# A change to a kernel

A Trainium2 kernel in raw Bass. Each change is traced through the code before it is run; then its result is given, and at the end why.

## The inputs

From the reference program:

~~~python
kernel_name = 'mk_prb_d1_jaxref_r8_cccf64'
_drawn_inputs = setup_inputs
def setup_inputs(seed: int=0):
    np.random.seed(seed)
    _w = jnp.asarray
    def _L0_attn_setup():
        import jax, jax.numpy as jnp
        import numpy as np
        HIDDEN = 256
        NUM_HEADS = 16
        Q_A_RANK = 192
        KV_A_RANK = 64
        Q_NOPE = 128
        Q_ROPE = 64
        Q_HEAD = Q_NOPE + Q_ROPE
        V_HEAD = 128
        K_PE = Q_ROPE
        ROPE_THETA = 10000.0
        ROPE_SCALE = 1.0
        EPS = 1e-06
        def rms_norm(x, w):
            var = jnp.mean(jnp.square(x), axis=-1, keepdims=True)
            return x * jax.lax.rsqrt(var + EPS) * w
        def rotate_half(x):
            x1, x2 = jnp.split(x, 2, axis=-1)
            return jnp.concatenate([-x2, x1], axis=-1)
        def apply_rotary(x, cos, sin):
            return x * cos + rotate_half(x) * sin
        key = jax.random.key(seed)
        ks = jax.random.split(key, 9)
        def init(k, shape):
            fan_in = shape[0]
            return (jax.random.normal(k, shape, dtype=jnp.float32) / np.sqrt(fan_in)).astype(jnp.float32)
        B, S = (2, 256)
        return {'h': jax.random.normal(ks[0], (B, S, HIDDEN), dtype=jnp.float32), 'w_q_a': init(ks[1], (HIDDEN, Q_A_RANK)), 'g_q_a': jnp.ones((Q_A_RANK,), dtype=jnp.float32), 'w_q_b': init(ks[2], (Q_A_RANK, NUM_HEADS * Q_HEAD)), 'w_kv_a': init(ks[3], (HIDDEN, KV_A_RANK + K_PE)), 'g_kv_a': jnp.ones((KV_A_RANK,), dtype=jnp.float32), 'w_kv_b': init(ks[4], (KV_A_RANK, NUM_HEADS * (Q_NOPE + V_HEAD))), 'w_o': init(ks[5], (NUM_HEADS * V_HEAD, HIDDEN))}
    _L0_attn_in = _L0_attn_setup()
    def _L0_ffn_setup():
        import jax, jax.numpy as jnp
        import numpy as np
        B, S, H = (2, 128, 256)
        E, K, F = (64, 8, 96)
        CAP = 64
        key = jax.random.key(seed)
        k1, k2, k3, k4, k5 = jax.random.split(key, 5)
        scale_h = 1.0 / np.sqrt(H)
        scale_f = 1.0 / np.sqrt(F)
        return {'hidden_states': jax.random.normal(k1, (B, S, H), jnp.float32), 'router_w': jax.random.normal(k2, (E, H), jnp.float32) * scale_h, 'w_gate': jax.random.normal(k3, (E, H, F), jnp.float32) * scale_h, 'w_up': jax.random.normal(k4, (E, H, F), jnp.float32) * scale_h, 'w_down': jax.random.normal(k5, (E, F, H), jnp.float32) * scale_f}
    _L0_ffn_in = _L0_ffn_setup()
    _d = {'L0_attn_h': _L0_attn_in['h'], 'L0_attn_w_q_a': _L0_attn_in['w_q_a'], 'L0_attn_g_q_a': _L0_attn_in['g_q_a'], 'L0_attn_w_q_b': _L0_attn_in['w_q_b'], 'L0_attn_w_kv_a': _L0_attn_in['w_kv_a'], 'L0_attn_g_kv_a': _L0_attn_in['g_kv_a'], 'L0_attn_w_kv_b': _L0_attn_in['w_kv_b'], 'L0_attn_w_o': _L0_attn_in['w_o'], 'L0_ffn_router_w': _L0_ffn_in['router_w'], 'L0_ffn_w_gate': _L0_ffn_in['w_gate'], 'L0_ffn_w_up': _L0_ffn_in['w_up'], 'L0_ffn_w_down': _L0_ffn_in['w_down']}
    _x0 = _d['L0_attn_h']
    _d['L0_attn_h'] = jax.random.normal(jax.random.fold_in(jax.random.key(seed), 1), (4, 512, 256), dtype=_x0.dtype)
    del _x0
    return _d
def setup_inputs(seed=0):
    import zlib
    import numpy as np
    out = dict(_drawn_inputs(seed))
    spreads = {'L0_attn_g_q_a': (1.0, 0.2), 'L0_attn_g_kv_a': (1.0, 0.2)}
    factors = {}
    for name, (base, spread) in spreads.items():
        noise = np.random.default_rng([zlib.crc32(name.encode()), seed]).standard_normal(out[name].shape)
        drawn = base * np.exp(spread * noise) if base else spread * noise
        out[name] = jnp.asarray(drawn.astype(out[name].dtype))
    for name, factor in factors.items():
        out[name] = (out[name] * factor).astype(out[name].dtype)
    return out
~~~

## The kernel

This version passes the check below. Parts that the changes do not touch are left out, as marked.

~~~python
from contextlib import ExitStack
import concourse.bass as bass
from concourse import mybir
ALU = mybir.AluOpType
ACT = mybir.ActivationFunctionType
AX = mybir.AxisListType
F32 = mybir.dt.float32
F16 = mybir.dt.float16
BF16 = mybir.dt.bfloat16
U32 = mybir.dt.uint32
P = 128
B, S, H = 4, 512, 256
T = B * S
NH, NOPE, ROPE, VD = 16, 128, 64, 128
RQ, RK = 192, 64
E, TOPK, F, CAP = 64, 8, 96, 64
NB = T // P
QB = S // P
HP = NH // 2
NC = H // P
SCALE = float((NOPE + ROPE) ** -0.5)
LN_EPS, RMS_EPS = 1e-5, 1e-6
W_KV, W_RT, W_W = RQ, RQ + RK + ROPE, RQ + RK + ROPE + E
A_DUP, A_KV, A_PE, A_RT, A_W = RQ, RQ + 64, RQ + 64 + RK, RQ + 64 + RK + ROPE, RQ + 64 + RK + ROPE + E
R_WT, R_W = H, H + E
MROWS = T + CAP
C_COS, C_SIN, C_ID, C_KEY, C_OFF, C_SLOT, C_MASK, C_W = 0, 256, 512, 640, 656, 658, 659, 787
QT = 32
NT = S // QT
TORDER = [[4 * i + n for i in (3, 0, 2, 1) for n in range(4)]]
TORDER += [[t for n in range(NT // 2) for t in (NT - 1 - n, n)]] * (B - 1)
UNITS = B * NT * 2
DVE_NORM = (12, 13, 14, 15)
def pair_of(hd):
    return hd // 8 * 4 + hd % 2 * 2 + hd // 4 % 2
HORDER = sorted(range(NH), key=lambda hd: (pair_of(hd), hd))
PAIRS = E // 2
ROUNDS = 9
QORDER = (1, 2, 0, 3)
HEADS_BEFORE = [0, 0, 1, 2, 3, 4, 5, 6, 8, 9, 10, 11, 12, 13, 15, NH, NH]
TOP_STEPS = [9, 11, 13, 14, 16, 17, 23, 25, 26, 28, 29, 31, 33, 36, 39, 41, 44, 47]
def heads_at(j):
    return range(HEADS_BEFORE[j], HEADS_BEFORE[j + 1])
def place(i):
    return QORDER[i // 16], i % 16
def table():
    import numpy as np
    c = np.zeros((P, C_W), np.float32)
    pos = np.arange(S, dtype=np.float32)
    inv = (1.0 / np.float32(10000.0) ** (np.arange(0, ROPE, 2, dtype=np.float32) / np.float32(ROPE))).astype(np.float32)
    ang = (pos[:, None] * inv[None, :]).astype(np.float32)
    cos, sin = np.cos(ang).astype(np.float32), np.sin(ang).astype(np.float32)
    for i in range(QB):
        rows = slice(i * P, (i + 1) * P)
        c[:, C_COS + i * 64:C_COS + (i + 1) * 64] = np.concatenate([cos[rows], cos[rows]], 1)
        c[:, C_SIN + i * 64:C_SIN + (i + 1) * 64] = np.concatenate([-sin[rows], sin[rows]], 1)
    p = np.arange(P)
    c[:, C_ID:C_ID + P] = np.eye(P)
    c[:, C_KEY:C_KEY + NB] = T - (p[:, None] + P * np.arange(NB)[None, :])
    c[:, C_OFF + 1] = np.where(p < CAP, 0, MROWS)
    c[:, C_SLOT] = p % CAP
    c[:, C_MASK:C_MASK + P] = np.where(p[None, :] > p[:, None] % QT, -1e30, 0.0)
    return c
def mla_moe_kernel(nc, h, w_q_a, g_q_a, w_q_b, w_kv_a, g_kv_a, w_kv_b, w_o, router_w, w_gate, w_up,
                   w_down, consts, out):
    x_d = h.rearrange("b (i p) n -> p (b i) n", p=P)
    out_d = out.rearrange("b (i p) n -> p (b i) n", p=P)
    rows_d = nc.dram_tensor("token_rows", [T + CAP, R_W], F32, kind="Internal").ap()
    first_d = nc.dram_tensor("first_tokens", [E, CAP], F32, kind="Internal").ap()
    moe_d = nc.dram_tensor("moe_sums", [2 * MROWS, H], F32, kind="Internal").ap()
    with ExitStack() as ctx:
        def sb(name, shape, dt):
            return ctx.enter_context(nc.sbuf_tensor(name, shape, dt))
        def sem(name):
            return ctx.enter_context(nc.semaphore(name))
        qreg = sb("queries", [P, B * HP * 2 * 2 * S], F16)
        Q = qreg[:, :].rearrange("p (b t c l n) -> p b t c l n", b=B, t=NT, c=2, l=2)
        QW = qreg[:, :].rearrange("p (b t c l k m q) -> p b t c l k m q", b=B, t=NT, c=2, l=2, k=4, m=2)
        OUTS = qreg[:, :].rearrange("p (r i h l w q) -> p r i h l w q", r=B, i=QB, h=2, l=2, w=HP)
        KT = sb("keys_t", [P, 2, T], F16)
        V = sb("values", [P, NB, RK], F32)
        WVO = sb("w_values_out", [P, 2, HP, H], F16)
        cst = sb("constants", [P, C_MASK], F32)
        ident = cst[:, C_ID:C_ID + P]
        identb = sb("identity_bf16", [P, P], BF16)
        maskb = sb("causal_mask", [P, P], BF16)
        KM = sb("first_of_halves", [P, 8 * ROUNDS + CAP], F32)
        EIGHT = sb("eight_keys", [P, 8], F32)
        K64 = sb("first_of_all", [E, CAP], F32)
        KX = sb("first_by_slot", [P, PAIRS], F32)
        ROWNO = sb("slot_rows", [P, PAIRS], F32)
        EMPTY = sb("slot_empty", [P, PAIRS], F32)
        small = sb("small", [P, 64], F32)
        early = qreg[:, :].bitcast(F32)
        at = [0]
        def room(n):
            a = early[:, at[0]:at[0] + n]
            at[0] += n
            return a
# ... lines 100 to 103 left out
        WKV = room(NH * 256).rearrange("p (h n) -> p h n", h=NH)
        WO = room(NH * H).rearrange("p (h n) -> p h n", h=NH)
        AL = room(NB * A_W).rearrange("p (j n) -> p j n", n=A_W)
        wa_at = at[0]
        WA = room(NC * W_W).rearrange("p (c n) -> p c n", c=NC)
# ... lines 109 to 124 left out
        WT = [KT[:, n, :].bitcast(F32)[:, 0:320] for n in range(2)]
        LR, SEL, EX = (x_sb.rearrange("p j n -> p (j n)")[:, i * NB * E:(i + 1) * NB * E]
                            .rearrange("p (j e) -> p j e", e=E) for i in range(3))
        SELK = SEL.rearrange("p (j a) e -> p j a e", a=2)
        assert wa_at + NC * W_W + H >= wa_at + T // 2 and wa_at >= 3 * HP * 2 * S
        KEYT = early[:, wa_at:wa_at + T // 2]
        assert TOPK == 8 and CAP % 8 == 0 and 8 * ROUNDS >= CAP
        ROPA, ROPB = ([xnT[:, 0, S * g + 256 * n:S * g + 256 * n + 256].rearrange("p (j e) -> p j e", e=E)
                       for g in range(QB)] for n in range(2))
        KHL = [xnT[:, 1, S * g:S * g + S].bitcast(F16).rearrange("p (l j n) -> p l j n", l=2, n=P) for g in range(QB)]
# ... lines 135 to 137 left out
        WCOL = [wcol[:, n:n + 1] for n in range(2)]
        idx = sb("indices", [P, 8], U32)
        at[0] = 0
        def lot(n):
            a = work[:, at[0]:at[0] + n]
            at[0] += n
            return a
        WC0 = lot(2 * NH * P // 2).bitcast(F16).rearrange("p (l n) -> p l n", l=2)
        WC1 = lot(NH * P // 2).bitcast(F16)
        QA = lot(4 * T // 2).bitcast(F16).rearrange("p (l j c t) -> p l j c t", l=2, c=2, t=P)
        QAH = [work[:, at[0] + 512 * g:at[0] + 512 * g + 512] for g in range(2)]
        QAH += [x_sb.rearrange("p j n -> p (j n)")[:, 3 * NB * E + 512 * g:3 * NB * E + 512 * g + 512] for g in range(2)]
        QAH = [a.bitcast(F16).rearrange("p (n t) -> p n t", n=4) for a in QAH]
        QAL = AL[:, :, 0:P].bitcast(F16)
        QR = [lot(512).rearrange("p (h n) -> p h n", h=4) for _ in range(2)]
        RT = [lot(256).rearrange("p (h n) -> p h n", h=4) for _ in range(2)]
        rows_at = at[0]
        ROWS = lot(NB * R_W).rearrange("p (j n) -> p j n", n=R_W)
        at[0] = 0
        PR = [lot(2 * S).rearrange("p (s k) -> p s k", s=2) for _ in range(4)]
        PT = lot(2 * 2 * S).rearrange("p (c s k) -> p c s k", c=2, s=2)
        XB = [xb0[:, :], lot(R_W)]
        Y = [lot(H) for _ in range(2)]
        XBT = lot(H).rearrange("p (c n) -> p c n", c=NC)
        EG, GR, HM = (lot(F) for _ in range(3))
        HMT = lot(P)
# ... lines 164 to 169 left out
        WGU = []
        WD = []
# ... lines 172 to 175 left out
        MA, MB, XR = (lot(NB * H).rearrange("p (j n) -> p j n", n=H) for _ in range(3))
# ... lines 177 to 179 left out
        bank = ctx.enter_context(nc.psum_tensor("psum", [P, 8, 512], F32))
# ... lines 181 to 218 left out
        def unit(g):
            b, v, c = g // (2 * NT), g // 2 % NT, g % 2
            return b, TORDER[b][v], c
        def keys(t):
            return QT * (t + 1)
        def blocks(t):
            return t // 4 + 1
        def normed_by_dve(g):
            return sum(unit(n)[1] in DVE_NORM for n in range(g + 1))
        def heads(a, n=NH):
            return a.rearrange("p (h n) -> p h n", h=n)
        def after(eng, semaphore, value):
            if not isinstance(value, int) or value > 0:
                eng.wait_ge(semaphore, value)
        def one(i):
            return bass.ds(i, 1)
        @block.sync
        def _(sp):
            def load_x(g):
                sp.dma_start(x_sb[:, 4 * g:4 * g + 4, :], x_d[:, 4 * g:4 * g + 4, :]).then_inc(s_x[g], 16)
            def load_heads(h):
                a = slice(8 * h, 8 * h + 8)
                sp.dma_start(WQ0[:, a, :].rearrange("p h n -> p (h n)"), w_q_b[0:P, 8 * RQ * h:8 * RQ * h + 8 * RQ])\
                    .then_inc(s_whead[h], 16)
                sp.dma_start(WQ1[0:RQ - P, a, :].rearrange("p h n -> p (h n)"),
                             w_q_b[P:RQ, 8 * RQ * h:8 * RQ * h + 8 * RQ]).then_inc(s_whead[h], 16)
                sp.dma_start(WKV[0:RK, a, :].rearrange("p h n -> p (h n)"), w_kv_b[:, 2048 * h:2048 * h + 2048])\
                    .then_inc(s_whead[h], 16)
            def load_out(h):
                a = slice(8 * h, 8 * h + 8)
                sp.dma_start(WO[:, a, :], w_o.rearrange("(h v) n -> v h n", v=VD)[:, a, :]).then_inc(s_wo[h], 16)
# ... lines 250 to 266 left out
            def keys_across(g):
                for l, semaphore in ((0, s_khi), (1, s_klo)):
                    sp.wait_ge(semaphore, 2 * g + 2)
                    sp.dma_start_transpose(KT[:, l, g * S:(g + 1) * S].rearrange("p (j t) -> p j t", t=P),
                                           KHL[g][:, l, :, :].rearrange("p j n -> p (j n)")).then_inc(s_ktd, 16)
            def queries_across(g):
                a = slice(4 * g, 4 * g + 4)
                sp.wait_ge(s_qahi, 4 * g + 4)
                sp.dma_start_transpose(QA[:, 0, a, :, :].rearrange("p j c t -> p (j c) t"),
                                       QAH[g].rearrange("p n t -> p (n t)")).then_inc(s_qad[g], 16)
                for j in range(4 * g, 4 * g + 4):
                    sp.wait_ge(s_qalo, j + 1)
                    sp.dma_start_transpose(QA[:, 1, j, :, :], QAL[:, j, :]).then_inc(s_qad[g], 16)
# ... lines 280 to 288 left out
            def slot_weights(k, n, p):
                sp.wait_ge(s_xb[k], n * 16)
                for e in range(2):
                    r = slice(e * CAP, (e + 1) * CAP)
                    sp.dma_start(WCOL[k][r, :], XB[k][r, bass.ds(p * 2 + (R_WT + e), 1)],
                                 allow_slow_non_contiguous=True).then_inc(s_wc[k], 16)
            def load_weights(q, p):
                for g, w in enumerate((w_gate, w_up)):
                    sp.dma_start(WGU[q][:, :, g, :],
                                 w[bass.ds(p * 2, 2), :, :].rearrange("e (p c) f -> p e (c f)", c=NC))\
                        .then_inc(s_w[q], 16)
                sp.dma_start(WD[q][0:F, :, :], w_down[bass.ds(p * 2, 2), :, :].rearrange("e f n -> f e n"))\
                    .then_inc(s_w[q], 16)
# ... lines 302 to 329 left out
            for b in range(B):
                j = slice(b * QB, b * QB + QB)
                sp.dma_start(XR[:, j, :], x_d[:, j, :]).then_inc(s_bl[b], 16)
            sp.wait_ge(s_add, 16 * PAIRS)
            moe_v = [moe_d[a * MROWS:a * MROWS + T, :].rearrange("(j p) n -> p j n", p=P) for a in range(2)]
            for b in range(B):
# ... lines 336 to 343 left out
        def _(pool):
# ... lines 345 to 357 left out
                    pool.wait_ge(s_ropk, 3 * g + 3)
                    pool.tensor_tensor(ROPA[g], ROPA[g], ROPB[g], ALU.add).then_inc(s_kr, 1)
            def key_low(g, part):
                a = slice(4 * g, 4 * g + 4)
                pool.wait_ge(s_khi, 2 * g + part + 1)
                x, n = ((V[:, a, :], slice(0, RK)), (ROPA[g], slice(RK, P)))[part]
                pool.tensor_tensor(KHL[g][:, 1, :, n], x, KHL[g][:, 0, :, n], ALU.subtract).then_inc(s_klo, 1)
            def token_keys(n):
                pool.wait_ge(s_sel, n + 1)
                pool.tensor_tensor(SELK[:, :, n, :], SELK[:, :, n, :], cst[:, C_KEY + 8 * n:C_KEY + 8 * n + 8].unsqueeze(2)
                                   .broadcast_to([P, 8, E]), ALU.mult).then_inc(s_selk, 1)
            pool.wait_ge(s_cst, 32)
            for g in range(3):
                for part in range(4):
                    key_rope(g, part)
                if g > 0:
                    for part in range(2):
                        key_low(g - 1, part)
                if g == 2:
                    token_keys(0)
            def fetch(q, p):
                pool.wait_ge(s_no, p + 1)
                after(pool, s_y, p - 1)
                pool.indirect_dma_start(XB[q % 2], None, rows_d,
                                        bass.IndirectOffsetOnAxis(idx[:, 2 * q:2 * q + 1], 0),
                                        bounds_check=T + CAP - 1).then_inc(s_xb[q % 2], 16)
            def norm(g):
                _, t, _ = unit(g)
                pool.wait_ge(s_rin, g + 1)
                for s in range(1 if t in DVE_NORM else 2):
                    x = PR[g % 4][:, s, 0:keys(t)]
                    pool.tensor_scalar(x, x, rinv[:, g % 4, s:s + 1], 1.0, ALU.mult, ALU.mult).then_inc(s_nrm[s], 1)
            def add_rows(q, p):
                pool.wait_ge(s_y, p + 1)
                after(pool, s_add, p * 16)
                pool.indirect_dma_start(moe_d, bass.IndirectOffsetOnAxis(idx[:, 2 * q + 1:2 * q + 2], 0), Y[q % 2], None,
                                        bounds_check=2 * MROWS - 1, compute_op=ALU.add).then_inc(s_add, 16)
            def rope(g, m):
                i = (m // 4) % QB
                qr = QR[m % 4][:, :, 64:P]
                pool.wait_ge(s_nope, g + 1)
                cos = cst[:, C_COS + i * 64:C_COS + (i + 1) * 64].unsqueeze(1).broadcast_to([P, 4, ROPE])
                pool.tensor_tensor(qr, qr, cos, ALU.mult).then_inc(s_cos, 1)
                pool.wait_ge(s_cos, g + 1)
                pool.tensor_tensor(qr, qr, RT[m % 4], ALU.add).then_inc(s_rope, 1)
            for i in range(4 * NB):
                if i == 4:
                    token_keys(1)
                if i in (8, 11, 14, 17):
                    key_rope(3, i // 3 - 2)
                if i in (20, 22):
                    key_low(2, i // 2 - 10)
                if i in (28, 29):
                    key_low(3, i - 28)
                if i == 4 * NB - 1:
                    pool.wait_ge(s_rowsd, 48)
                    fetch(0, 0)
                rope(i, i % 16)
            norm(0)
            pool.wait_ge(s_qt, 4 * NB)
            fetch(1, 1)
            pool.wait_ge(s_moe0, 16)
            for p in range(PAIRS):
                g = 4 * p
                norm(g + 1)
                norm(g + 2)
                if 0 < p < PAIRS - 1:
                    fetch((p + 1) % 4, p + 1)
                norm(g + 3)
                if p > 0:
                    add_rows((p - 1) % 4, p - 1)
                if p + 1 < PAIRS:
                    norm(g + 4)
            add_rows((PAIRS - 1) % 4, PAIRS - 1)
            def base(j):
                pool.wait_ge(s_bl[j // QB], 48)
                pool.tensor_tensor(MA[:, j, :], MA[:, j, :], MB[:, j, :], ALU.add).then_inc(s_moe, 1)
                pool.wait_ge(s_moe, j + 1)
                pool.tensor_tensor(XR[:, j, :], XR[:, j, :], MA[:, j, :], ALU.add).then_inc(s_base, 1)
            for j in range(NB):
                base(j)
        @block.scalar
        def _(act):
            act.dma_start(rt_row[0:E, :], router_w).then_inc(s_wa, 16)
            wqa = w_q_a.rearrange("(c p) n -> p c n", p=P)
            act.dma_start(WA[:, :, 0:RQ], wqa).then_inc(s_wa, 16)
            act.dma_start(WA[:, :, W_KV:W_RT], w_kv_a.rearrange("(c p) n -> p c n", p=P)).then_inc(s_wa, 16)
            act.wait_ge(s_warm, 1)
            act.activation(small[:, 40:41], small[:, 40:41], ACT.Sqrt)
            act.dma_start(gq[:, 0:1], g_q_a[0:P].unsqueeze(1)).then_inc(s_g, 16)
            act.dma_start(gq[0:RQ - P, 1:2], g_q_a[P:RQ].unsqueeze(1)).then_inc(s_g, 16)
            for n in range(2):
                act.dma_start(gk[64 * n:64 * n + 64, :], g_kv_a.unsqueeze(1)).then_inc(s_g, 16)
            def root(g):
                act.wait_ge(s_var, g + 1)
                act.activation(sd[:, 4 * g:4 * g + 4], ve[:, 4 * g:4 * g + 4], ACT.Sqrt).then_inc(s_sd, 1)
            root(0)
            act.wait_ge(s_rt, 1)
            act.wait_ge(s_wa, 48)
            act.activation(WA[:, :, W_RT:W_W], bank[:, 2, 0:2 * E].rearrange("p (c e) -> p c e", c=NC), ACT.Copy)\
                .then_inc(s_rte, 1)
            def xt_out(g):
                for c in range(NC):
                    act.wait_ge(s_xt, g * NC + c + 1)
                    act.activation(xnT[:, c, g * S:(g + 1) * S], bank[:, c, :], ACT.Copy).then_inc(s_xte, 1)
            def first_out(j):
                act.wait_ge(s_a, j + 1)
                act.activation(AL[:, j, 0:RQ], bank[:, 2 + j % 2, 0:RQ], ACT.Copy)
                act.activation(AL[:, j, A_DUP:A_W], bank[:, 2 + j % 2, P:W_W], ACT.Copy).then_inc(s_al, 1)
                act.wait_ge(s_al, j + 1)
                if j >= 1:
                    act.wait_ge(s_ssq, j)
                act.activation(sq_junk, AL[:, j, 0:RQ], ACT.Square, accum_out=ssq[:, 0, j:j + 1]).then_inc(s_ssq, 1)
            def wt_out(hd):
                act.wait_ge(s_wt, hd + 1)
                after(act, s_vo, hd - 1)
                act.activation(WT[hd % 2], bank[:, 4 + hd % 2, 0:320], ACT.Copy).then_inc(s_wte, 1)
            def heads_high(hd):
                if hd % 2 == 1:
                    n = hd // 2
                    act.wait_ge(s_vo, hd + 1)
                    act.activation(WVO[:, 0, n, :], bank[:, 6, 0:H], ACT.Copy, scale=gk).then_inc(s_hivo, 1)
                if hd % 4 == 3:
                    r = hd // 4
                    a = slice(8 * (r // 2) + r % 2, 8 * (r // 2) + 8, 2)
                    act.wait_ge(s_cb, 4)
                    act.activation(heads(WC0[:, 0, :])[:, a, 0:64], heads(bank[:, 7, 0:256], 4), ACT.Copy,
                                   scale=gs[:, 0:1]).then_inc(s_hic, 1)
                    act.activation(heads(WC1)[0:64, a, 0:64], heads(bank[0:64, 7, 256:512], 4), ACT.Copy,
                                   scale=gs[0:64, 1:2]).then_inc(s_hic, 1)
            def scale_root(g):
                act.wait_ge(s_rv, 2 * g + 2)
                act.activation(rsd[:, :, 4 * g:4 * g + 4], rv[:, :, 4 * g:4 * g + 4], ACT.Sqrt).then_inc(s_rsd, 1)
            def qa_high(j):
                act.wait_ge(s_rr, j // 4 + 1)
                if j == 8:
                    act.wait_ge(s_xn, QB)
                act.activation(QAH[j // 4][:, j % 4, :], AL[:, j, 0:A_KV], ACT.Copy, scale=rr[:, 0, j:j + 1])\
                    .then_inc(s_qahi, 1)
            def keys_high(g):
                act.wait_ge(s_v, 4 * g + 4)
                act.activation(KHL[g][:, 0, :, 0:RK], V[:, 4 * g:4 * g + 4, :], ACT.Copy).then_inc(s_khi, 1)
                act.wait_ge(s_kr, g + 1)
                act.activation(KHL[g][:, 0, :, RK:P], ROPA[g], ACT.Copy).then_inc(s_khi, 1)
# ... lines 502 to 535 left out
            def four_heads(g, m):
                act.wait_ge(s_ropa, g + 1)
                after(act, s_qt, g - 3)
                act.activation(QR[m % 4].rearrange("p h n -> p (h n)"), bank[:, m % 4, :], ACT.Copy).then_inc(s_nope, 1)
            def q_high(g, b, m):
                act.wait_ge(s_qt, g + 1)
                n, i = m % 4, m // 4
                act.activation(QW[:, b, 4 * i:4 * i + 4, n // 2, 0, :, n % 2, :],
                               bank[:, 4 + n, :].rearrange("p (k t q) -> p t k q", k=4, t=4), ACT.Copy).then_inc(s_qhi, 1)
            def keys_by_expert():
                for n in range(2):
                    act.wait_ge(s_selt, n + 1)
                    act.activation(KEYT[:, n * S:(n + 1) * S], bank[:, 6 + n, :], ACT.Copy).then_inc(s_key, 1)
            def shares_exp(j):
                act.wait_ge(s_nm, j // 8 + 1)
                act.activation(EX[:, j, :], AL[:, j, A_RT:A_W], ACT.Exp, bias=nm8[:, j:j + 1],
                               accum_out=den[:, 0, j:j + 1]).then_inc(s_ex, 1)
            def shares_out(j):
                act.wait_ge(s_den, 1)
                act.activation(EX[:, j, :], EX[:, j, :], ACT.Copy, scale=den[:, 2, j:j + 1]).then_inc(s_rowsw, 1)
# ... lines 556 to 565 left out
                        keys_high(2)
                    if 2 <= i < 18:
                        shares_exp(i - 2)
                    if i in (13, 16, 19, 21):
                        qa_high((13, 16, 19, 21).index(i) + 12)
                    if 22 <= i < 30:
                        shares_out(2 * i - 44)
                        shares_out(2 * i - 43)
                    if i == 24:
                        keys_high(3)
                    if i == 4 * NB - 1:
                        act.wait_ge(s_proj, 4 * NB)
                        exps(0)
                    if m == 0 and b == 2:
                        act.wait_ge(s_qad[0], 80)
                        act.wait_ge(s_qad[1], 80)
                    if m == 0 and b == 0:
                        act.wait_ge(s_ktd, 128)
                        act.wait_ge(s_rowsd, 48)
                        for g in (2, 3):
                            act.wait_ge(s_qad[g], 80)
                    if m == 0 and b == 3:
                        act.wait_ge(s_moe0, 16)
                        act.wait_ge(s_tk, 3 * ROUNDS)
                    q_high(i, b, m)
            def exps(g):
                _, t, _ = unit(g)
                n = blocks(t) * P
                act.wait_ge(s_max, g + 1)
                for s in range(2):
                    ins = act.activation(PR[g % 4][:, s, 0:n], bank[:, 2 * (g % 2) + s, 0:n], ACT.Exp,
                                         bias=nmax[:, g % 4, s:s + 1], accum_out=sums[:, g % 4, s:s + 1])
                ins.then_inc(s_exp, 1)
            def pt_out(g):
                _, t, c = unit(g)
                n = blocks(t) * P
                act.wait_ge(s_pt[1], g + 1)
                act.activation(PT[:, c, 1, 0:n], bank[:, 5, 0:n], ACT.Copy).then_inc(s_pte[1], 1)
            def o_high(v):
                b, t, _ = unit(2 * v)
                act.wait_ge(s_pv, v + 1)
                act.activation(OUTS[:, b // 2, t // 4, b % 2, 0, :, t % 4 * QT:(t % 4 + 1) * QT], heads(bank[:, 6, 0:2 * P], HP),
                               ACT.Copy).then_inc(s_ohi, 1)
            def experts(g):
                f = g % 4
                if f == 0:
                    act.wait_ge(s_f, g + 1)
                    act.activation(XBT.rearrange("p c n -> p (c n)"), bank[:, 7, 0:H], ACT.Copy).then_inc(s_xbt, 1)
                if f == 1:
                    act.wait_ge(s_f, g + 1)
                    act.activation(EG, bank[:, 7, 0:F], ACT.Tanh, scale=0.5).then_inc(s_eg, 1)
                if f == 2:
                    act.wait_ge(s_f, g + 1)
                    act.activation(HMT[0:F, :], bank[0:F, 7, 0:P], ACT.Copy).then_inc(s_hmt, 1)
            four_heads(0, 0)
            four_heads(1, 1)
            queries()
            exps(1)
            act.wait_ge(s_qt, 4 * NB)
            for p in range(PAIRS):
                g, more = 4 * p, p + 1 < PAIRS
                exps(g + 2)
                pt_out(g)
                experts(g)
                if p > 0:
                    o_high(2 * p - 1)
                pt_out(g + 1)
                exps(g + 3)
                experts(g + 1)
                if more:
                    exps(g + 4)
                o_high(2 * p)
                pt_out(g + 2)
                experts(g + 2)
                pt_out(g + 3)
                if more:
                    exps(g + 5)
            o_high(UNITS // 2 - 1)
        @block.vector
        def _(dve):
            step = [0]
            def link(ins):
                step[0] += 1
                ins.then_inc(s_dv, 1)
                dve.wait_ge(s_dv, step[0])
            def statistics(g):
                dve.wait_ge(s_x[g], 16)
                for j in range(4 * g, 4 * g + 4):
                    ins = dve.bn_stats(bn6[:, j, :], x_sb[:, j, :])
                link(ins)
                for j in range(4 * g, 4 * g + 4):
                    ins = dve.bn_aggr(mv[:, j, :], bn6[:, j, :])
                link(ins)
                dve.tensor_scalar(ve[:, 4 * g:4 * g + 4], mv[:, 4 * g:4 * g + 4, 1], LN_EPS, None, ALU.add)\
                    .then_inc(s_var, 1)
            def rsqrt(y, root, v, t):
                link(dve.reciprocal(y, root))
                link(dve.tensor_tensor(t, y, y, ALU.mult))
                link(dve.tensor_tensor(t, t, v, ALU.mult))
                link(dve.tensor_scalar(t, t, -0.5, 1.5, ALU.mult, ALU.add))
                return dve.tensor_tensor(y, y, t, ALU.mult)
            def normalise(g):
                dve.wait_ge(s_sd, g + 1)
                a = slice(4 * g, 4 * g + 4)
                link(rsqrt(rs[:, a], sd[:, a], ve[:, a], nt[:, a]))
                for j in range(4 * g, 4 * g + 4):
                    ins = dve.tensor_scalar(ROWS[:, j, 0:H], x_sb[:, j, :], mv[:, j, 0:1], rs[:, j:j + 1],
                                            ALU.subtract, ALU.mult)
                ins.then_inc(s_xn, 1)
            for g in range(2):
                statistics(g)
                normalise(g)
            dve.wait_ge(s_cst, 32)
            dve.tensor_copy(identb[:, :], ident).then_inc(s_cb, 1)
            dve.tensor_copy(maskb[:, :], late_c[:, 0:P]).then_inc(s_cb, 1)
            dve.wait_ge(s_g, 64)
            dve.tensor_scalar(gs[:, 0:1], gq[:, 0:1], SCALE, None, ALU.mult).then_inc(s_cb, 1)
            dve.tensor_scalar(gs[0:64, 1:2], gq[0:64, 1:2], SCALE, None, ALU.mult).then_inc(s_cb, 1)
            def key_weights(h):
                a = slice(8 * h, 8 * h + 8)
                dve.wait_ge(s_whead[h], 48)
                dve.tensor_scalar(WKV[0:RK, a, 0:NOPE], WKV[0:RK, a, 0:NOPE], gk[0:RK, :], None, ALU.mult).then_inc(s_wk, 1)
            def router_max(j):
                dve.wait_ge(s_al, j + 1)
                dve.max(M8[:, j, :], AL[:, j, A_RT:A_W]).then_inc(s_m8, 1)
                after(dve, s_ssk, j)
                dve.tensor_tensor_reduce(out=kv_junk, in0=AL[:, j, A_KV:A_PE], in1=AL[:, j, A_KV:A_PE], scale=1.0,
                                         scalar=0.0, op0=ALU.mult, op1=ALU.add, accum_out=ssq[:, 1, j:j + 1])\
                    .then_inc(s_ssk, 1)
            def variances(g):
                a = slice(4 * g, 4 * g + 4)
                dve.wait_ge(s_ssq, 4 * g + 4)
                dve.wait_ge(s_ssk, 4 * g + 4)
                dve.tensor_scalar(rv[:, 0, a], ssq[:, 0, a], 1.0 / RQ, RMS_EPS, ALU.mult, ALU.add).then_inc(s_rv, 1)
                dve.tensor_scalar(rv[:, 1, a], ssq[:, 1, a], 1.0 / RK, RMS_EPS, ALU.mult, ALU.add).then_inc(s_rv, 1)
            def scales(g):
                a = slice(4 * g, 4 * g + 4)
                dve.wait_ge(s_rsd, g + 1)
                rsqrt(rr[:, :, a], rsd[:, :, a], rv[:, :, a], rt[:, :, a]).then_inc(s_rr, 1)
                dve.wait_ge(s_rr, g + 1)
                for j in range(4 * g, 4 * g + 4):
                    dve.tensor_scalar(V[:, j, :], AL[:, j, A_KV:A_PE], rr[:, 1, j:j + 1], None, ALU.mult).then_inc(s_v, 1)
            def qa_low(j):
                dve.wait_ge(s_qahi, j + 1)
                low_scaled(QAL[:, j, :], AL[:, j, 0:A_KV], rr[:, 0, j:j + 1], QAH[j // 4][:, j % 4, :]).then_inc(s_qalo, 1)
            def below_max(n):
                a = slice(8 * n, 8 * n + 8)
                dve.wait_ge(s_m8, 8 * n + 8)
                dve.tensor_scalar(nm8[:, a], M8[:, a, 0], -1.0, None, ALU.mult).then_inc(s_nm, 1)
            def without_best(g):
                dve.wait_ge(s_m8, 4 * g + 4)
                for j in range(4 * g, 4 * g + 4):
                    ins = dve.match_replace(LR[:, j, :], M8[:, j, :], AL[:, j, A_RT:A_W], -3e38)
                link(ins)
            def chosen(n):
                a = slice(8 * n, 8 * n + 8)
                dve.tensor_tensor(SELK[:, :, n, :], LR[:, a, :], AL[:, a, A_RT:A_W], ALU.not_equal).then_inc(s_sel, 1)
            def low_scaled(dst, src, scale, high):
                return dve.scalar_tensor_tensor(out=dst, in0=src, scalar=scale, in1=high, op0=ALU.mult,
                                                op1=ALU.subtract)
# ... lines 726 to 738 left out
            def rope_low(n):
                dve.wait_ge(s_pehi, n + 1)
                if n == 0:
                    low_scaled(heads(WC0[:, 1, :])[:, :, 64:P], WQ0[:, :, NOPE:RQ], gs[:, 0:1],
                               heads(WC0[:, 0, :])[:, :, 64:P]).then_inc(s_pelo, 1)
                else:
                    low_scaled(heads(WC1)[64:P, :, 64:P], WQ1[0:64, :, NOPE:RQ], gs[0:64, 1:2],
                               heads(WC1)[0:64, :, 64:P]).then_inc(s_pelo, 1)
# ... lines 747 to 796 left out
            def q_low(g, b, m):
                dve.wait_ge(s_qhi, g + 1)
                n, i = m % 4, m // 4
                q = [QW[:, b, 4 * i:4 * i + 4, n // 2, l, :, n % 2, :]
                     for l in range(2)]
                dve.tensor_tensor(q[1], bank[:, 4 + n, :].rearrange("p (k t q) -> p t k q", k=4, t=4), q[0],
                                  ALU.subtract).then_inc(s_qlo, 1)
            def first_of_halves(n, half):
                after(dve, s_tk, 3 * n + half)
                dve.tensor_copy(small[0:1, 48 + half:49 + half], cst[0:1, 0:1])
                if half == 0:
                    dve.max(EIGHT[:, :], KEYT).then_inc(s_tk, 1)
                else:
                    dve.match_replace(KEYT, EIGHT[:, :], KEYT, 0.0).then_inc(s_tk, 1)
                    dve.tensor_copy(KM[:, n * 8:n * 8 + 8], EIGHT[:, :]).then_inc(s_tk, 1)
# ... lines 812 to 820 left out
            def row_numbers():
                dve.wait_ge(s_kx, 32)
                dve.tensor_scalar(EMPTY[:, :], KX[:, :], 0.0, cst[:, C_SLOT:C_SLOT + 1], ALU.is_equal, ALU.mult)
                link(dve.tensor_scalar(ROWNO[:, :], KX[:, :], -1.0, float(T), ALU.mult, ALU.add))
                link(dve.tensor_tensor(ROWNO[:, :], ROWNO[:, :], EMPTY[:, :], ALU.add))
            def indices(q, p):
                after(dve, s_add, (p - 3) * 16)
                dve.tensor_tensor(idx[:, 2 * q:2 * q + 2], ROWNO[:, one(p)].broadcast_to([P, 2]),
                                  cst[:, C_OFF:C_OFF + 2], ALU.add).then_inc(s_no, 1)
            def queries():
                for i in range(4 * NB):
# ... lines 832 to 835 left out
                    if i == 4 * NB - 1:
                        row_max(0)
                    if i == 0:
                        variances(3)
# ... lines 840 to 856 left out
                    if i > 0:
                        q_low(i - 1, *place(i - 1))
                    if last and m < 8:
                        first_of_all(m)
                    if last and m == 11:
                        row_numbers()
                        for q in range(2):
                            indices(q, q)
                row_max(1)
                q_low(4 * NB - 1, *place(4 * NB - 1))
            def row_max(g):
                _, t, _ = unit(g)
                dve.wait_ge(s_sc, g + 1)
                x = 2 * (g % 2)
                dve.tensor_reduce(nmax[:, g % 4, :], bank[:, x:x + 2, 0:keys(t)], AX.X, ALU.max, negate=True)\
                    .then_inc(s_max, 1)
            def recip(g):
                _, t, _ = unit(g)
                dve.wait_ge(s_exp, g + 1)
                dve.reciprocal(rinv[:, g % 4, :], sums[:, g % 4, :]).then_inc(s_rin, 1)
                if t in DVE_NORM:
                    x = PR[g % 4][:, 1, 0:keys(t)]
                    dve.wait_ge(s_rin, g + 1)
                    dve.tensor_scalar(x, x, rinv[:, g % 4, 1:2], None, ALU.mult).then_inc(s_nrmv, 1)
            def pt_out(g):
                _, t, c = unit(g)
                n = blocks(t) * P
                dve.wait_ge(s_pt[0], g + 1)
                dve.tensor_copy(PT[:, c, 0, 0:n], bank[:, 4, 0:n]).then_inc(s_pte[0], 1)
            def o_low(v):
                b, t, _ = unit(2 * v)
                dve.wait_ge(s_ohi, v + 1)
                o = [OUTS[:, b // 2, t // 4, b % 2, l, :, t % 4 * QT:(t % 4 + 1) * QT] for l in range(2)]
                dve.tensor_tensor(o[1], heads(bank[:, 6, 0:2 * P], HP), o[0], ALU.subtract).then_inc(s_olo, 1)
            def experts(g):
                p, f = g // 4, g % 4
                q = p % 4
                if f == 1:
                    dve.wait_ge(s_eg, p + 1)
                    dve.scalar_tensor_tensor(out=GR, in0=EG, scalar=1.0, in1=bank[:, 7, 0:F], op0=ALU.add, op1=ALU.mult)\
                        .then_inc(s_hd, 1)
                    dve.wait_ge(s_hd, p + 1)
                    dve.scalar_tensor_tensor(out=HM, in0=GR, scalar=0.5, in1=bank[:, 7, F:2 * F], op0=ALU.mult,
                                             op1=ALU.mult).then_inc(s_hm, 1)
                if f == 3:
                    dve.wait_ge(s_f, g + 1)
                    after(dve, s_add, p * 16 - 16)
                    dve.wait_ge(s_wc[q % 2], p // 2 * 32 + 32)
                    dve.tensor_scalar(Y[q % 2], bank[:, 7, 0:H], WCOL[q % 2], None, ALU.mult).then_inc(s_y, 1)
            dve.wait_ge(s_rowsd, 32)
            for g in (0, 1):
                dve.wait_ge(s_qad[g], 80)
            rotate(0, 0)
            rotate(1, 1)
            rotate(2, 2)
            queries()
            recip(0)
            row_max(2)
            recip(1)
            pt_out(0)
            for p in range(PAIRS):
                g, more = 4 * p, p + 1 < PAIRS
                if 0 < p < PAIRS - 1:
                    indices((p + 1) % 4, p + 1)
                recip(g + 2)
                row_max(g + 3)
                pt_out(g + 1)
                if p > 0:
                    o_low(2 * p - 1)
                if more:
                    row_max(g + 4)
                recip(g + 3)
                experts(g + 1)
                pt_out(g + 2)
                o_low(2 * p)
                if more:
                    row_max(g + 5)
                pt_out(g + 3)
                if more:
                    recip(g + 4)
                    row_max(g + 6)
                experts(g + 3)
                if more:
                    recip(g + 5)
                    pt_out(g + 4)
            o_low(UNITS // 2 - 1)
            def finish(j):
                dve.wait_ge(s_fin, j + 1)
                dve.wait_ge(s_base, j + 1)
                dve.tensor_tensor(XR[:, j, :], bank[:, j % 8, 0:H], XR[:, j, :], ALU.add).then_inc(s_o, 1)
            for j in range(NB):
                finish(j)
        @block.tensor
        def _(pe):
            pe.wait_ge(s_cst, 32)
            pe.wait_ge(s_wa, 48)
            for c in range(NC):
                ins = pe.transpose(bank[:, 2, c * E:(c + 1) * E], rt_row[0:E, c * P:(c + 1) * P], ident[0:E, 0:E])
            ins.then_inc(s_rt, 1)
            def x_t(g):
                pe.wait_ge(s_xn, g + 1)
                for c in range(NC):
                    if g >= 1:
                        pe.wait_ge(s_xte, (g - 1) * NC + c + 1)
                    for n in range(4):
                        ins = pe.transpose(bank[:, c, n * P:(n + 1) * P], ROWS[:, 4 * g + n, c * P:(c + 1) * P], ident)
                    ins.then_inc(s_xt, 1)
            def first(j):
                pe.wait_ge(s_xte, (j // 4 + 1) * NC)
                if j >= 2:
                    pe.wait_ge(s_al, j - 1)
                for c in range(NC):
                    ins = pe.matmul(bank[:, 2 + j % 2, 0:W_W], xnT[:, c, j * P:(j + 1) * P], WA[:, c, :],
                                    start=(c == 0), stop=(c == NC - 1))
                ins.then_inc(s_a, 1)
            def head_t(hd):
                if hd % 8 == 0:
                    pe.wait_ge(s_wk, hd // 8 + 1)
                if hd >= 2:
                    pe.wait_ge(s_wte, hd - 1)
                o = bank[:, 4 + hd % 2, :]
                x = HORDER[hd]
                pe.transpose(o[:, 0:P], WQ0[:, x, 0:NOPE], ident)
                pe.transpose(o[:, P:RQ], WQ1[0:64, x, 0:NOPE], ident[0:64, 0:64])
                pe.transpose(o[:, RQ:256], WKV[0:64, x, 0:NOPE], ident[0:64, 0:64])
                pe.transpose(o[:, 256:320], WKV[0:64, x, NOPE:256], ident[0:64, 0:64]).then_inc(s_wt, 1)
            def head_products(hd):
                pe.wait_ge(s_wte, hd + 1)
                if hd % 8 == 0:
                    pe.wait_ge(s_wo[hd // 8], 16)
                x = HORDER[hd]
                w, n, k = WT[hd % 2], hd // 2, hd % 4
                if k == 0:
                    after(pe, s_loc, hd // 2)
                pe.matmul(bank[:, 7, k * 64:(k + 1) * 64], w[:, 0:P], w[:, RQ:256], start=True, stop=True)
                ins = pe.matmul(bank[0:64, 7, 256 + k * 64:320 + k * 64], w[:, P:RQ], w[:, RQ:256], start=True, stop=True)
                if k == 3:
                    ins.then_inc(s_cmb, 1)
                if hd % 2 == 0:
                    after(pe, s_lovo, n)
                r = 64 * (hd % 2)
                pe.matmul(bank[r:r + 64, 6, 0:H], w[:, 256:320], WO[:, x, :], start=True, stop=True)\
                    .then_inc(s_vo, 1)
            x_t(0)
            pe.wait_ge(s_rte, 1)
            for j in range(NB):
# ... lines 1003 to 1011 left out
            def keys_by_expert():
                pe.wait_ge(s_selk, 2)
                for n in range(2):
                    for j in range(NB // 4):
                        ins = pe.transpose(bank[:, 6 + n, j * P:(j + 1) * P],
                                           SELK[:, 4 * n + j, :, :].rearrange("p a e -> p (a e)"), ident)
                    ins.then_inc(s_selt, 1)
# ... lines 1019 to 1030 left out
            def q_t(g, m):
                pe.wait_ge(s_rope, g + 1)
                after(pe, s_qlo, g - 3)
                for k in range(4):
                    ins = pe.transpose(bank[:, 4 + m % 4, k * P:(k + 1) * P], QR[m % 4][:, k, :], ident)
                ins.then_inc(s_qt, 1)
# ... lines 1037 to 1053 left out
            def scores(g):
                b, t, c = unit(g)
                nk, n = keys(t), blocks(t) * P
                after(pe, s_exp, g - 1)
                for s in range(2):
                    o = bank[:, 2 * (g % 2) + s, :]
                    q = [Q[:, b, t, c, l, s * P:(s + 1) * P] for l in range(2)]
                    k = [KT[:, l, b * S:b * S + nk] for l in range(2)]
                    pe.matmul(o[:, 0:nk], q[0], k[0], start=True, stop=False)
                    pe.matmul(o[:, 0:nk], q[0], k[1], start=False, stop=False)
                    pe.matmul(o[:, 0:nk], q[1], k[0], start=False, stop=True)
                    ins = pe.matmul(o[:, nk - QT:n], identb[:, :], maskb[:, 0:n - nk + QT], start=False, stop=True,
                                    skip_group_check=True)
                ins.then_inc(s_sc, 1)
            def probs_t(g):
                _, t, _ = unit(g)
                done = normed_by_dve(g)
                for s in range(2):
                    if s == 0:
                        pe.wait_ge(s_nrm[0], g + 1)
                    elif t in DVE_NORM:
                        pe.wait_ge(s_nrmv, done)
                    else:
                        pe.wait_ge(s_nrm[1], g + 1 - done)
                    after(pe, s_pte[s], g)
                    for k in range(blocks(t)):
                        ins = pe.transpose(bank[:, 4 + s, k * P:(k + 1) * P], PR[g % 4][:, s, k * P:(k + 1) * P], ident)
                    ins.then_inc(s_pt[s], 1)
            def values(v):
                b, t, _ = unit(2 * v)
                for s in range(2):
                    pe.wait_ge(s_pte[s], 2 * v + 2)
                after(pe, s_olo, v)
                for k in range(blocks(t)):
                    for s in range(2):
                        ins = pe.matmul(bank[64 * s:64 * s + 64, 6, 0:2 * P], V[:, b * QB + k, :],
                                        PT[:, :, s, k * P:(k + 1) * P], start=(k == 0), stop=(k == blocks(t) - 1))
                ins.then_inc(s_pv, 1)
            def experts(g):
                p, f = g // 4, g % 4
                q = p % 4
                if f == 0:
                    pe.wait_ge(s_xb[q % 2], p // 2 * 16 + 16)
                    after(pe, s_y, p)
                    for c in range(NC):
                        ins = pe.transpose(bank[:, 7, c * P:(c + 1) * P], XB[q % 2][:, c:H:NC], ident)
                if f == 1:
                    pe.wait_ge(s_xbt, p + 1)
                    pe.wait_ge(s_w[q], p // 4 * 48 + 48)
                    for c in range(NC):
                        for e in range(2):
                            r = 64 * e
                            ins = pe.matmul(bank[r:r + 64, 7, 0:2 * F].rearrange("p (g n) -> p g n", g=2),
                                            XBT[:, c, r:r + 64], WGU[q][:, e, :, c * F:(c + 1) * F],
                                            start=(c == 0), stop=(c == NC - 1))
                if f == 2:
                    pe.wait_ge(s_hm, p + 1)
                    ins = pe.transpose(bank[0:F, 7, 0:P], HM, ident)
                if f == 3:
                    pe.wait_ge(s_hmt, p + 1)
                    for e in range(2):
                        r = 64 * e
                        ins = pe.matmul(bank[r:r + 64, 7, 0:H], HMT[0:F, r:r + 64], WD[q][0:F, e, :], start=True,
                                        stop=True)
                ins.then_inc(s_f, 1)
            pe.wait_ge(s_cb, 2)
            pe.wait_ge(s_xte, QB * NC)
            pe.wait_ge(s_al, NB)
            pe.wait_ge(s_pelo, 2)
            pe.wait_ge(s_loc, 8)
            pe.wait_ge(s_wte, NH)
            for i in range(3):
                project(i)
            queries()
            pe.wait_ge(s_qlo, 4 * NB)
            scores(2)
            probs_t(0)
            experts(0)
            for p in range(PAIRS):
                g, more = 4 * p, p + 1 < PAIRS
                scores(g + 3)
                probs_t(g + 1)
                if more:
                    scores(g + 4)
                experts(g + 1)
                values(2 * p)
                probs_t(g + 2)
                if more:
                    scores(g + 5)
                experts(g + 2)
                probs_t(g + 3)
                if more:
                    scores(g + 6)
                experts(g + 3)
                values(2 * p + 1)
                if more:
                    probs_t(g + 4)
                    experts(g + 4)
            def project_out(j):
                b, n = j // QB, j % QB
                after(pe, s_o, j - 7)
                for hp in range(HP):
                    o = [OUTS[:, b // 2, n, b % 2, l, hp, :] for l in range(2)]
                    for k, (x, w) in enumerate(((0, 0), (0, 1), (1, 0))):
                        ins = pe.matmul(bank[:, j % 8, 0:H], o[x], WVO[:, w, hp, :], start=(hp == 0 and k == 0),
                                        stop=(hp == HP - 1 and k == 2))
                ins.then_inc(s_fin, 1)
            pe.wait_ge(s_exp, UNITS)
            for j in range(NB):
                pe.wait_ge(s_olo, NT * (j // QB + 1))
                if j == 4:
                    pe.wait_ge(s_y, PAIRS)
                    pe.wait_ge(s_olo, UNITS // 2)
                project_out(j)
_INS = ['L0_attn_h', 'L0_attn_w_q_a', 'L0_attn_g_q_a', 'L0_attn_w_q_b', 'L0_attn_w_kv_a', 'L0_attn_g_kv_a',
        'L0_attn_w_kv_b', 'L0_attn_w_o', 'L0_ffn_router_w', 'L0_ffn_w_gate', 'L0_ffn_w_up', 'L0_ffn_w_down']
_OUTS = [((B, S, H), 'float32')]
def kernel(**inputs):
    import numpy as _np
    import concourse.bacc as _bacc
    from concourse import mybir as _mybir
    from concourse.bass_utils import run_bass_kernel_spmd as _run
    nc = _bacc.Bacc("TRN2", target_bir_lowering=False, num_devices=1)
    arrays, args = {}, []
    for name in _INS:
        a = _np.ascontiguousarray(inputs[name])
        arrays[f"in_{name}_dram"] = a
        args.append(nc.dram_tensor(f"in_{name}_dram", a.shape, _mybir.dt.from_np(a.dtype), kind="ExternalInput").ap())
    arrays["constants_dram"] = table()
    args.append(nc.dram_tensor("constants_dram", (P, C_W), F32, kind="ExternalInput").ap())
    for i, (shape, dtype) in enumerate(_OUTS):
        dt = _mybir.dt.from_np(_np.dtype(dtype))
        args.append(nc.dram_tensor(f"out_{i}_dram", shape, dt, kind="ExternalOutput").ap())
    mla_moe_kernel(nc, *args)
    r = _run(nc, [arrays], core_ids=[0])
    got = tuple(r.results[0][f"out_{i}_dram"] for i in range(len(_OUTS)))
    return got[0]
~~~

## The check

Each version is built for the chip and then run in the instruction-level simulator with its race detector on. The run must end, and the outputs must be finite and agree with the reference within bounds. A version can fail by a data race, a semaphore race, a deadlock, NaN or inf, wrong values, a read of memory that it has not written, or a refusal by the build. The simulator fills memory that was never written with NaN and refuses most reads of bytes that still belong to an earlier tile.

## Change 1, to the kernel above

~~~diff
--- before.py
+++ after.py
@@ -27,8 +27,7 @@
 C_COS, C_SIN, C_ID, C_KEY, C_OFF, C_SLOT, C_MASK, C_W = 0, 256, 512, 640, 656, 658, 659, 787
 QT = 32
 NT = S // QT
-TORDER = [[4 * i + n for i in (3, 0, 2, 1) for n in range(4)]]
-TORDER += [[t for n in range(NT // 2) for t in (NT - 1 - n, n)]] * (B - 1)
+TORDER = [[4 * i + n for i in (3, 0, 2, 1) for n in range(4)]] * B
 UNITS = B * NT * 2
 DVE_NORM = (12, 13, 14, 15)
 def pair_of(hd):
@@ -417,17 +416,18 @@
             pool.wait_ge(s_qt, 4 * NB)
             fetch(1, 1)
             pool.wait_ge(s_moe0, 16)
+            norm(1)
             for p in range(PAIRS):
                 g = 4 * p
-                norm(g + 1)
-                norm(g + 2)
                 if 0 < p < PAIRS - 1:
                     fetch((p + 1) % 4, p + 1)
+                norm(g + 2)
                 norm(g + 3)
                 if p > 0:
                     add_rows((p - 1) % 4, p - 1)
                 if p + 1 < PAIRS:
                     norm(g + 4)
+                    norm(g + 5)
             add_rows((PAIRS - 1) % 4, PAIRS - 1)
             def base(j):
                 pool.wait_ge(s_bl[j // QB], 48)
@@ -625,17 +625,17 @@
             for p in range(PAIRS):
                 g, more = 4 * p, p + 1 < PAIRS
                 exps(g + 2)
+                if p > 0:
+                    o_high(2 * p - 1)
                 pt_out(g)
                 experts(g)
-                if p > 0:
-                    o_high(2 * p - 1)
                 pt_out(g + 1)
                 exps(g + 3)
                 experts(g + 1)
                 if more:
                     exps(g + 4)
+                pt_out(g + 2)
                 o_high(2 * p)
-                pt_out(g + 2)
                 experts(g + 2)
                 pt_out(g + 3)
                 if more:
@@ -919,25 +919,25 @@
                 if 0 < p < PAIRS - 1:
                     indices((p + 1) % 4, p + 1)
                 recip(g + 2)
+                if p > 0:
+                    o_low(2 * p - 1)
                 row_max(g + 3)
                 pt_out(g + 1)
-                if p > 0:
-                    o_low(2 * p - 1)
                 if more:
                     row_max(g + 4)
                 recip(g + 3)
                 experts(g + 1)
                 pt_out(g + 2)
+                if more:
+                    recip(g + 4)
+                    row_max(g + 5)
+                pt_out(g + 3)
                 o_low(2 * p)
                 if more:
-                    row_max(g + 5)
-                pt_out(g + 3)
-                if more:
-                    recip(g + 4)
                     row_max(g + 6)
+                    recip(g + 5)
                 experts(g + 3)
                 if more:
-                    recip(g + 5)
                     pt_out(g + 4)
             o_low(UNITS // 2 - 1)
             def finish(j):
@@ -1128,10 +1128,10 @@
             pe.wait_ge(s_qlo, 4 * NB)
             scores(2)
             probs_t(0)
-            experts(0)
             for p in range(PAIRS):
                 g, more = 4 * p, p + 1 < PAIRS
                 scores(g + 3)
+                experts(g)
                 probs_t(g + 1)
                 if more:
                     scores(g + 4)
@@ -1148,7 +1148,6 @@
                 values(2 * p + 1)
                 if more:
                     probs_t(g + 4)
-                    experts(g + 4)
             def project_out(j):
                 b, n = j // QB, j % QB
                 after(pe, s_o, j - 7)
~~~

### Trace

1. The diff, in order.
 - `TORDER`: batches 1 to 3 take batch 0's tile order. It feeds `unit`, hence Q, KT and OUTS slices, `blocks`, `keys`, `DVE_NORM`.
 - Pool: `norm(1)` before the loop, `fetch` first, `norm(g + 5)` at the tail. Touches `PR`, `rinv`, `XB`, `s_nrm`, `s_xb`.
 - ACT: `o_high(2p-1)` before `pt_out(g)`, `o_high(2p)` after `pt_out(g+2)`. Banks 5 and 6.
 - DVE: `o_low`, `recip(g+4)`, `row_max(g+5)`, `recip(g+5)` move. Banks 0 to 3 and 6, `rinv`, `nmax`.
 - PE: `experts(g)` moves behind `scores(g+3)`. Bank 7.

2. Does the new order let OUTS overwrite unread queries? A batch of qreg is 16384 elements, a Q tile 1024. `OUTS[b//2, t//4, b%2, l]` starts at (b//2)·16384 + (t//4)·4096 + (b%2)·2048 + l·1024. Batch 0, tile 12 writes Q tiles 12 and 13. `o_low(0)` writes tile 13, read by scores(2) and (3); both precede `values(0)` on PE, which `s_pv` and `s_ohi` put ahead of it. Batch 1 writes batch 0's tiles 4i+2 and 4i+3, whose scores all ended. Batches 2 and 3 write batch 1's region. Nothing unread is hit.

3. Do normalisation counts still match? Tile 12 is now first in every batch. At g=32, `normed_by_dve` is 8+1=9, so PE waits `s_nrmv` 9; at g=40, t=8, done is 16 and `s_nrm[1]` must reach 25, exactly the 41 units less 16. The counts come from `unit`, so they follow.

4. Is `rinv` overwritten early? `recip(g+4)` now precedes `pt_out(g+3)` and rewrites g's slot. DVE has passed `pt_out(g+1)`, waiting `s_pt[0]` ≥ g+2; PE gives that after probs_t(g) with s=1, which waited for both normalisations. `recip(g+5)` follows `pt_out(g+3)`, so g+1's readers ended.

5. PR, sums and nmax: `exps(g+4)` follows ACT's `pt_out(g)`, waiting for the last transpose of PR[g%4]. `exps(g+5)` follows `pt_out(g+1)`. `row_max(g+6)` overwrites nmax of g+2, after `recip(g+2)` saw `s_exp` g+3.

6. Can PT or bank 6 be overwritten? `pt_out(g+2)` waits for probs_t(g+2), issued after `values(2p)`; the Trainium skill's TensorE page states that matmuls complete in program order. `values(2p+1)` waits `s_olo` 2p+1, and `o_low` waits `s_ohi`, so the three engines take bank 6 in turn.

7. Does delaying `o_low(2p)` past `pt_out(g+3)` close a cycle? PE reaches probs_t(g+3) through scores(g+5), needing `s_exp` g+4, and experts(g+2), needing `s_hm` p+1. DVE gives `s_hm` earlier. `pt_out(g+2)` supplies `s_pte`. Only `values(2p+1)` needs the delayed `o_low`, and it comes later. ACT's `o_high(2p)` needs `values(2p)`, before probs_t(g+2). No cycle there.

8. Can Pool block at `norm(g+5)`? It needs `recip(g+5)`, hence `exps(g+5)`, hence `row_max(g+5)` and ACT's `pt_out(g+3)`. Those need normalisations up to g+3. `row_max(g+6)` ahead of it needs scores(g+6) and `s_exp` g+5, from `exps(g+4)`. All are available. Pool's next `fetch` needs `indices(p+2)`; DVE first passes experts(g+3) and `pt_out(g+4)`, needing norm(g+4), already issued.

9. Trips. p=0: scores(3) needs `s_exp` 2, from `exps(1)`; experts(0) needs fetch(0,0), issued during queries, and bank 7 is free after `s_qlo` 64. p=15: fetch(0,16) needs `s_no` 17 and `s_y` 15, both from p≤15. p=31: no `more`; probs_t(127) needs norm(127), issued at the loop's norm(g+3), and recip(127) precedes it.

10. Moved experts(g): `after(pe, s_y, p)` guards bank 7. That wait also proves the previous HM, HMT and XBT reads ended. XB[(p+1)%2] is rewritten only after `s_y` p, and idx only after `s_add` (p-2)·16.

11. The tail: projection into banks 0 to 3 follows `s_exp` 128. j=4 waits `s_y` 32 and `s_olo` 64. Batch groups remain in order, so `NT * (b + 1)` still names finished batches. SP's refill is left out; the pair order and increments it could wait on are unchanged.

12. Weighing: no fault found. The riskiest access is `recip(g+4)` on rinv, closed by `dve.wait_ge(s_pt[0], g + 1)` in `pt_out(g+1)`. The forecast is a pass, with slight doubt over the omitted SP lines.

Verdict before the run: it passes the check (chance of passing: 90 in 100).

### Result

The version passed the check.

## Why change 1 passed

A near version deadlocked:

~~~text
DeadlockException: Deadlock detected!
simulate(): machine quiescent with 25 timeline(s) still parked — deadlock:
  core 0 I-157: parked on SemWait { wait: SyncWait { sync_type: semaphore, id: 194, ant_name: Some("s_xb0"), wait_mode: sem_ge_imm, wait_value: Some(32), wait_reg: None }, receive_overhead_ns: 0 }
  core 0 I-2160: parked on SemWait { wait: SyncWait { sync_type: semaphore, id: 184, ant_name: Some("s_pt1"), wait_mode: sem_ge_imm, wait_value: Some(7), wait_reg: None }, receive_overhead_ns: 8 }
[cut]
~~~

From that version to this one:

~~~diff
--- before.py
+++ after.py
@@ -917,4 +917,6 @@
             for p in range(PAIRS):
                 g, more = 4 * p, p + 1 < PAIRS
+                if 0 < p < PAIRS - 1:
+                    indices((p + 1) % 4, p + 1)
                 recip(g + 2)
                 if p > 0:
@@ -927,6 +929,4 @@
                 experts(g + 1)
                 pt_out(g + 2)
-                if 0 < p < PAIRS - 1:
-                    indices((p + 1) % 4, p + 1)
                 if more:
                     recip(g + 4)
~~~

The tightest place is Pool's `fetch((p + 1) % 4, p + 1)`, which now stands ahead of `norm(g + 2)`. It starts with `pool.wait_ge(s_no, p + 1)`, in which `p` is the pair being fetched, so everything after it on Pool waits for DVE's `indices` of that pair.

In the passing version DVE issues `indices((p + 1) % 4, p + 1)` first in the iteration. The latest normalisation that reaching it depends on is `norm(g)`, through `pt_out(g)` at the end of the iteration before, and Pool has already issued that one ahead of the fetch.

The near version put `indices` behind `pt_out(g + 2)`. At p=1, `fetch(2, 2)` waits for `s_no` 3. DVE reaches `indices(2, 2)` only after `pt_out(6)`, which waits for `s_pt[0]` 7. PE's `probs_t(6)` needs `s_nrm[0]` 7, and that comes from `norm(6)`, queued behind the fetch on Pool. The cycle closes.

The message fits. A wait for `s_xb0` 32 is for the second gather into `XB[0]`, pair 2, which never starts. The wait for `s_pt1` 7 is likely ACT's `pt_out(6)`. The printed part does not show Pool's or DVE's wait.

The deciding rule comes from the code: a queue blocked at a wait cannot issue the later instruction that the awaited chain needs. The unchanged `indices` position satisfies it. The other moves also keep their guards, such as `values(2p)` ahead of `probs_t(g + 2)` on PE.

The trace in hindsight. The forecast was right. Step 8 decided it: DVE reaches the next `indices` through `pt_out(g+4)`, "needing norm(g+4), already issued", which is the dependency that the near version broke. Step 12 ranked the `rinv` reuse as riskiest, while the near version's run shows the `fetch` and `indices` order to be the fragile place.

Step 3 is false in "at g=40, t=8": `unit(40)` gives batch 1, v=4, and `TORDER` gives t=0. Its counts still hold: done is 16, and 41 less 16 is 25.

Step 11 rested on the left-out `refill` lines. The result settles that doubt for the simulator; a chip was not run.

To carry over. When a blocking fetch moves ahead of other work on its queue, trace the producer of its semaphore back through every wait before it, and check that none needs work now queued behind the fetch.
